# A change to a kernel

A Trainium2 kernel in raw Bass. Each change is traced through the code before it is run; then its result is given, and at the end why.

## The inputs

The reference program's inputs, by name, type and shape:

~~~text
x: float32 [2048, 128]
adj: int32 [2048, 2048]
L0_gnn_W_heads: float32 [8, 128, 128]
L0_gnn_a1: float32 [8, 128]
L0_gnn_a2: float32 [8, 128]
L0_gnn_W_out: float32 [1024, 128]
L0_gnn_b_out: float32 [128]
L1_gnn_W: float32 [128, 128]
L1_gnn_r: float32 [256, 1]
L2_gnn_W: float32 [128, 128]
L2_gnn_a: float32 [256, 1]
L3_gnn_W: float32 [128, 128]
L3_gnn_a: float32 [256, 1]
~~~

## The kernel

This version passes the check below. Parts that the changes do not touch are left out, as marked.

~~~python
import concourse.bass as bass
from concourse import mybir
from contextlib import ExitStack
def gat_stack(nc, x, adj_t, w0, w0_t, a0, w_out, b_out, w1_t, w1, r1, w2, w2_t, av2, w3, w3_t, av3, out):
    fp32, bf16, i32 = mybir.dt.float32, mybir.dt.bfloat16, mybir.dt.int32
    ALU, ACT, AX = mybir.AluOpType, mybir.ActivationFunctionType, mybir.AxisListType
    N, D = x.shape
    H = w0.shape[0]
    P = 128
    NT = N // P
    CH = N // 2
    NK = CH // P
    VW = D + 1
    RING = 8
    PER_BANK = 512 // VW
    NB = -(-NK // PER_BANK)
# ... lines 17 to 23 left out
    ALPHA, EPS = 0.2, 1e-5
    PARTS = (((0, 4), (4, 4)), ((0, 4), (4, 2)), ((6, 2),))
# ... lines 26 to 28 left out
    with ctx:
        def sb(name, shape, dt=fp32):
            return ctx.enter_context(nc.sbuf_tensor(name, shape, dt))
        def sem(name):
            return ctx.enter_context(nc.semaphore(name))
        adjT = sb("adjT", [P, NT, N], bf16)
        stage = sb("stage", [P, STAGE, CH], i32)
        probs = sb("probs", [P, RING, CH])
        rho = sb("rho", [P, N])
        rho_rows = sb("rho_rows", [H, N])
        V = sb("V", [P, NT, VW])
        X = sb("X", [P, NT, D])
# ... lines 41 to 48 left out
        s2_all = sb("s2_all", [P, NT, H])
# ... lines 50 to 61 left out
        ident_neg = sb("ident_neg", [P, P])
# ... lines 63 to 68 left out
        cmax = sb("cmax", [P, H])
        scores = sb("scores", [P, NT])
        late_max = sb("late_max", [P, 1])
        late_part = sb("late_part", [P, 1])
        neg_c = sb("neg_c", [P, 2])
# ... lines 74 to 80 stand in the diff
        v_all = sb("v_all", [P, H, NT])
        t_now = sb("t_now", [P, NT])
        v_now = sb("v_now", [P, NT])
        den = sb("den", [P, 4, NK])
# ... lines 85 to 87 left out
        acc = ctx.enter_context(nc.psum_tensor("acc", [P, 2, NB, 512], fp32))
        side = ctx.enter_context(nc.psum_tensor("side", [P, 2, 512], fp32))
        score_bank = acc[:, 0, 2, :]
        CT, CC, CW = 264, 396, 480
        FT, FC = 140, 270
        first_scores = acc[:, 1, 2, :]
        idle_first = first_scores[:, 300:300 + P]
        first_banks = [side[:, 0, :], side[:, 1, :], acc[:, 1, 0, :], acc[:, 1, 1, :]]
        first_xn = [xn, rows[:, 0, :, :]]
        spare_bank, max_bank = acc[:, 0, 2, 0:2 * P], acc[:, 0, 2, 2 * P:3 * P]
        x_in = [sem(f"x_in{c}") for c in range(2)]
        w0_in = sem("w0_in")
        w0t_in = sem("w0t_in")
        w_in = sem("w_in")
# ... lines 102 to 113 left out
        first_v = sem("first_v")
        first_half = sem("first_half")
        first_copied = sem("first_copied")
# ... lines 117 to 126 left out
        cmaxT_psum = sem("cmaxT_psum")
# ... lines 128 to 130 left out
        tv_ready = sem("tv_ready")
        s1_psum = sem("s1_psum")
        neg_c_ready = sem("neg_c_ready")
        rho_ready = sem("rho_ready")
# ... lines 135 to 142 left out
        probs_ready = sem("probs_ready")
# ... lines 144 to 146 left out
        rows_ready = sem("rows_ready")
# ... lines 148 to 175 left out
        ident_neg_zero = sem("ident_neg_zero")
        ident_neg_ready = sem("ident_neg_ready")
        late_rho_ready = sem("late_rho_ready")
        late_t_ready = sem("late_t_ready")
# ... lines 180 to 185 stand in the diff
        fill_made = sem("fill_made")
        fill_added = sem("fill_added")
        x_shifted = sem("x_shifted")
        out_done = sem("out_done")
# ... lines 190 to 194 left out
        def first_group(t):
            b, g = t // PER_BANK, t % PER_BANK
            return acc[:, b // NB, b % NB, g * MW:(g + 1) * MW]
        V_odd = stage[:, :, :].rearrange("p s c -> p (s c)")[:, 0:NT * VW].bitcast(fp32).rearrange("p (t w) -> p t w", t=NT)
        V_of = [V, V_odd]
# ... lines 200 to 223 left out
        def slot_of(n, p, j):
            at = (j % 4) * width(p) if p == 2 else 0
            return probs[:, slot_no(n, p, j) % RING, at:at + width(p)]
        @block.sync
        def _(sp):
            for c in range(2):
                sp.dma_start(X[:, c * NK:(c + 1) * NK, :], x_v[:, c * NK:(c + 1) * NK, :]).then_inc(x_in[c], 16)
# ... lines 231 to 234 left out
            for n in range(2 * NT):
# ... lines 236 to 238 left out
                sp.dma_start(stage[:, n % STAGE, :], adj_t[j * P:(j + 1) * P, c * CH:(c + 1) * CH]).then_inc(adj_in[n % STAGE], 16)
            for p in range(3):
                t0, t1 = tiles_of(p)[0], tiles_of(p)[-1] + 1
                sp.wait_ge(x_written, chunk_no(4, p))
                sp.dma_start(out_v[:, t0:t1, :], X[:, t0:t1, :]).then_inc(out_done, 16)
            sp.wait_ge(out_done, 48)
        @block.gpsimd
        def _(pool):
# ... lines 247 to 250 left out
            nc.gpsimd.memset(ident_neg[:, :], 0.0).then_inc(ident_neg_zero, 1)
            pool.wait_ge(ident_neg_zero, 1)
            nc.gpsimd.affine_select(out=ident_neg[:, :], in_=ident_neg[:, :], compare_op=ALU.not_equal, fill=-(1 - ALPHA),
                                    base=0, pattern=[[-1, P]], channel_multiplier=1).then_inc(ident_neg_ready, 1)
# ... lines 255 to 261 left out
            for l, a in enumerate((r1, av2, av3)):
                pool.dma_start(aL_sb[:, l, :], a).then_inc(w_in, 16)
            pool.dma_start(bias_rep[:, :], b_out.rearrange("(o d) -> o d", o=1).to_broadcast([P, D])).then_inc(w_in, 16)
            pool.dma_start(Wout[:, :, :], w_out.rearrange("(h d) o -> d h o", h=H)).then_inc(w_in, 16)
            def load_rho(h, c):
                pool.dma_start(rho[:, c * CH:(c + 1) * CH],
                               rho_dram[bass.ds(h, 1), c * CH:(c + 1) * CH].to_broadcast([P, CH])).then_inc(rho_in[c], 16)
            for i, c in enumerate((1, 0)):
                pool.wait_ge(rho_ready, 2 * i + 4)
                pool.dma_start(rho_dram[:, c * CH:(c + 1) * CH], rho_rows[:, c * CH:(c + 1) * CH]).then_inc(rho_stored, 16)
# ... lines 272 to 274 left out
            with pool.Fori(0, H - 1) as h:
                for c in range(2):
                    pool.wait_ge(probs_ready, h * (2 * NT) + (c + 1) * NT)
                    load_rho(h + 1, c)
        @block.tensor
        def _(pe):
# ... lines 281 to 299 left out
            def project(q, g, w, before=None):
                if g >= 2:
                    pe.wait_ge(v_ready, q * 4 + g - 1)
                elif before is not None:
                    pe.wait_ge(x_added, before + g)
                for k in range(4):
                    j = 4 * g + k
                    last = nc.tensor.matmul(side[:, g % 2, k * D:(k + 1) * D], hT[:, j * P:(j + 1) * P], w,
                                            start=True, stop=True)
# ... lines 309 to 315 stand in the diff
            def keep_warm(count, where):
                for k in range(count):
                    nc.tensor.matmul(where, ident[:, :], ident[:, :], start=True, stop=True)
            def mean_rows(m, w, heads, sem_free, value):
                pe.wait_ge(hmean_ready, m)
                if heads > 1:
                    pe.wait_ge(w0_in, 16)
                pe.wait_ge(sem_free, value)
                cols = min(512, heads * D)
                for k in range(heads * D // cols):
                    last = nc.tensor.matmul(side[:, k, 0:cols], hmean[:, 1:2].to_broadcast([P, P]),
                                            w[:, k * cols:(k + 1) * cols], start=True, stop=True)
                last.then_inc(meanw_psum, 1)
            def unit(u, c, q, asides=()):
# ... lines 330 to 346 stand in the diff
                    last.then_inc(summed, 1)
                    for at, work in asides:
                        if at == j:
                            work()
            def late_unit(n, p, asides):
                c, v = half_of(p), V_of[n % 2]
# ... lines 353 to 366 stand in the diff
                                                skip_group_check=True)
                        if k == groups(p)[-1]:
                            last.then_inc(summed, 1)
                        if i == len(groups(p)) // 2 - 1 and (j, 0) in asides:
# ... lines 371 to 373 left out
            def transpose_rows(p, i, reader, value):
                first, count = PARTS[p][i]
# ... lines 376 to 378 left out
                for k in range(count):
                    last = nc.tensor.transpose(bank[:, k * P:(k + 1) * P], rows[:, 0, first + k, :], ident[:, :])
                last.then_inc(late_hp_psum, 1)
            def project_rows(p, i):
                first, count = PARTS[p][i]
                pe.wait_ge(late_hp_ready, chunk_no(1, p, i))
                for k in range(count):
                    last = nc.tensor.matmul(chunk_bank(p, i)[:, k * D:(k + 1) * D], hpT[:, first + k, :],
                                            Wout[:, H - 1, :], start=True, stop=True)
                last.then_inc(late_proj_psum, 1)
            def transpose_normed(n, p, i, reader, value):
                first, count = PARTS[p][i]
# ... lines 391 to 396 left out
                for k in range(count):
                    last = nc.tensor.transpose(chunk_bank(p, i)[:, k * P:(k + 1) * P], xn[:, first + k, :], ident[:, :])
                last.then_inc(hT_psum, 1)
            def late_wh(n, p, i):
                first, count = PARTS[p][i]
# ... lines 402 to 405 left out
                for k in range(first, first + count):
# ... lines 407 to 410 left out
            def late_s1(n, k, reader, value):
                to = acc[:, 0, k, :] if k < 2 else side[:, k % 2, :]
                pe.wait_ge(reader, value)
                nc.tensor.matmul(to, waL[:, n - 1, 0:1].to_broadcast([P, P]), hT[:, k * 512:(k + 1) * 512],
                                 start=True, stop=True).then_inc(late_s1_psum, 1)
            def spread_late_max(n):
                pe.wait_ge(late_max_ready, n)
                if n == 1:
                    pe.wait_ge(ident_neg_ready, 1)
                nc.tensor.matmul(max_bank, late_max[:, 0:1].to_broadcast([P, P]), ident_neg[:, :],
# ... lines 421 to 436 left out
            keep_warm(WARM_START[0], idle_first)
            pe.wait_ge(w0t_in, 32)
            for h in range(H):
                last = nc.tensor.matmul(score_bank[:, CW + 2 * h:CW + 2 * h + 2], W0t[:, h, :], a0_sb[:, h, :],
# ... lines 441 to 447 left out
            keep_warm(WARM_START[1], idle_first)
            wa1 = wa0[:, 0, :]
            wa_head = wa0[:, 0, 0:1].to_broadcast([P, P])
            keep_warm(WARM_START[1], idle_first)
# ... lines 452 to 455 left out
            first_spread_max()
            s1(1, wa_head, side[:, 1, :])
            def rows_of_heads(c):
# ... lines 459 to 465 stand in the diff
            pe.wait_ge(w_in, 11 * 16)
            with pe.Fori(0, H - 1) as h:
                w = head_of(W0, h + 1)
                unit(2 * h + 1, 1, h, aside(2 * h, h, head_of(Wout, h), 1) + (
# ... lines 470 to 473 left out
                unit(2 * h + 2, 0, h + 1, aside(2 * h + 1, h + 1, head_of(Wout, h), 0))
# ... lines 475 to 509 left out
            for n in range(1, 4):
                rest_of_scores(n)
                late_unit(n, 0, {} if n == 1 else
                          {(7, 1): lambda: mean_rows(n, WL[:, n - 1, 0:D], 1, late_rho_ready, 4 * n)})
                if n < 3:
                    bank_free = (late_rho_ready, 4 * n) if n == 1 else (meanw_ready, n)
                    late_unit(n, 1, {(13, 0): lambda: transpose_normed(n + 1, 0, 0, *bank_free),
                                     (14, 0): lambda: transpose_normed(n + 1, 0, 1, late_rho_ready, 4 * n),
# ... lines 518 to 523 left out
        def _(act):
            def cast(n0, n1):
                for n in range(n0, n1):
                    c, j = n // NT, n % NT
                    act.wait_ge(adj_in[n % STAGE], 16 * (n // STAGE + 1))
                    nc.scalar.activation(adjT[:, j, c * CH:(c + 1) * CH], stage[:, n % STAGE, :], ACT.Sign).then_inc(adj_ready, 1)
            def first_inverse_root():
                act.wait_ge(eps_ready, 1)
                act.wait_ge(var_ready, 1)
                nc.scalar.activation(nwt[:, 2, :], mv[:, :, 1], ACT.Ln, bias=eps_col[:, 0:1]).then_inc(log_ready, 1)
                act.wait_ge(log_ready, 1)
                nc.scalar.activation(nwt[:, 0, :], nwt[:, 2, :], ACT.Exp, scale=-0.5).then_inc(root_ready, 1)
            def first_transposed():
                act.wait_ge(rstd_ready, 1)
                for r in range(4):
                    for k in range(2, 4):
                        at = 4 * r + k
                        last = nc.scalar.activation(first_xn[r // 2][:, at % NK, :], X[:, at, :], ACT.Identity,
                                                    bias=nwt[:, 3, at:at + 1], scale=nwt[:, 0, at:at + 1])
# ... lines 543 to 546 left out
                                         accum_out=hsum[:, r:r + 1]).then_inc(first_hT_act, 1)
            def first_copy_wh(b):
                act.wait_ge(first_wh, b + 1)
                ins = nc.scalar.activation(V[:, PER_BANK * b:PER_BANK * (b + 1), 0:D],
# ... lines 551 to 570 stand in the diff
                                         bias=bias[:, 0:1], scale=-(1 - ALPHA)).then_inc(rho_ready, 1)
            def scale_v(q):
                for g in range(4):
                    act.wait_ge(wh_psum, (q - 1) * 4 + g + 1)
                    nc.scalar.activation(V[:, 4 * g:4 * g + 4, D], v_now[:, 4 * g:4 * g + 4], ACT.Copy)
                    for k in range(4):
                        last = nc.scalar.activation(V[:, 4 * g + k, 0:D], side[:, g % 2, k * D:(k + 1) * D], ACT.Copy,
                                                    scale=v_now[:, 4 * g + k:4 * g + k + 1])
                    last.then_inc(v_ready, 1)
            def copy_mean(m, heads):
                act.wait_ge(meanw_psum, m)
                cols = min(512, heads * D)
                for k in range(heads * D // cols):
                    last = nc.scalar.activation(mean_w[:, k * cols:(k + 1) * cols], side[:, k, 0:cols], ACT.Copy)
                last.then_inc(meanw_ready, 1)
                act.wait_ge(meanw_ready, m)
            def take_mean(w, count):
                nc.scalar.activation(mean_now[:, :], w, ACT.Copy).then_inc(mean_now_ready, 1)
                act.wait_ge(mean_now_ready, count)
            def fill_rows(c):
                for k in range(NK):
                    ins = nc.scalar.activation(fill[:, k, :], mean_now[:, :], ACT.Copy, scale=empty[:, c, k:k + 1])
                    if k % 4 == 3:
                        ins.then_inc(fill_ready, 1)
            def nonlinear(u, func):
                for b in range(2):
                    act.wait_ge(rows_ready, 2 * u + b + 2)
                    nc.scalar.activation(rows[:, 1, 4 * b:4 * b + 4, :], rows[:, 0, 4 * b:4 * b + 4, :],
                                         func).then_inc(act_ready, 1)
            def move_blocks(u):
                act.wait_ge(elu_ready, u + 1)
                for a in range(0, P, Q):
                    for b in range(0, D, Q):
                        last = nc.scalar.activation(hpT[b:b + Q, :, a:a + Q], rows[a:a + Q, 1, :, b:b + Q], ACT.Copy)
# ... lines 605 to 608 left out
            def next_head(h):
                nonlinear(2 * h, ACT.Exp)
                move_blocks(2 * h)
                nc.scalar.activation(v_now[:, :], v_all[:, bass.ds(h + 1, 1), :].rearrange("p a t -> p (a t)"),
                                     ACT.Copy).then_inc(tv_ready, 1)
                act.wait_ge(tv_ready, h + 3)
                scale_v(h + 1)
                fill_for(2 * h + 1, 1)
                nonlinear(2 * h + 1, ACT.Exp)
# ... lines 618 to 622 left out
            wa_scores = score_bank[:, CW:CW + 2 * H].rearrange("p (h s) -> p s h", s=2)
            nc.scalar.activation(W0s[:, D:MW], wa_scores[:, 1, :], ACT.Copy)
            nc.scalar.activation(wa0[:, :, :], wa_scores, ACT.Copy).then_inc(wa_ready, 1)
            first_transposed()
            for b in range(NB):
# ... lines 628 to 641 stand in the diff
            rho_exp(2, 1, H)
            cast(8, 12)
            first_scale_v(3)
            cast(12, 15)
            rho_exp(4, 0, H)
            cast(15, 22)
            copy_mean(1, H)
            take_mean(mean_w[:, 0:D], 1)
            cast(22, NT + 12)
            fill_for(0, 0)
            cast(NT + 12, 2 * NT)
# ... lines 653 to 656 left out
            def take_later_vectors():
                act.wait_ge(waL_psum, 1)
                nc.scalar.activation(WL[:, 0:3, D], side[:, 0, 1:6:2], ACT.Copy)
                nc.scalar.activation(waL[:, 0:3, :], side[:, 0, 0:6].rearrange("p (l s) -> p l s", l=3), ACT.Copy).then_inc(waL_ready, 1)
            def fill_of(c, done, value):
                act.wait_ge(done, value)
                for k in range(NK):
                    last = nc.scalar.activation(fill[:, k, :], mean_now[:, :], ACT.Copy, scale=empty[:, c, k:k + 1])
                last.then_inc(late_fill, 1)
            def late_exp_rows(n, p, i):
                first, count = PARTS[p][i]
                act.wait_ge(late_rows, rows_no(n, p, i))
                nc.scalar.activation(rows[:, 1, first:first + count, :], rows[:, 0, first:first + count, :],
                                     ACT.Exp).then_inc(late_exp, 1)
            def late_copy_rows(p, i):
                first, count = PARTS[p][i]
                act.wait_ge(late_hp_psum, chunk_no(1, p, i))
                nc.scalar.activation(hpT[:, first:first + count, :],
                                     chunk_bank(p, i)[:, 0:count * P].rearrange("p (k i) -> p k i", k=count),
                                     ACT.Copy).then_inc(late_hp_ready, 1)
            def nonlinear_late(n, p):
# ... lines 678 to 680 left out
                for first, count in PARTS[p]:
                    for k in range(first, first + count):
                        scale = late_den[:, c, 2, k:k + 1]
                        last = nc.scalar.activation(rows[:, 1, k, :], group(c, k)[:, 0:D], ACT.Gelu if n == 2 else ACT.Exp,
                                                    scale=scale)
                        if n > 2:
                            last = nc.scalar.activation(rows[:, 0, k, :], group(c, k)[:, 0:D], ACT.Relu, scale=scale)
                    last.then_inc(late_exp, 1)
            def late_inverse_root(n, p):
# ... lines 690 to 692 left out
                nc.scalar.activation(nwt[:, 2, t0:t1], mv[:, t0:t1, 1], ACT.Ln, bias=eps_col[:, 0:1]).then_inc(late_log, 1)
                act.wait_ge(late_log, number)
                nc.scalar.activation(nwt[:, 0, t0:t1], nwt[:, 2, t0:t1], ACT.Exp, scale=-0.5).then_inc(late_root, 1)
            def late_normed(n, p, parts=(0, 1)):
# ... lines 697 to 700 left out
                for i in parts:
                    first, count = PARTS[p][i]
                    for k in range(first + NORM_DVE[p][i], first + count):
                        t = half_of(p) * NK + k
                        last = nc.scalar.activation(xn[:, k, :], X[:, t, :], ACT.Identity, bias=nwt[:, 3, t:t + 1],
                                                    scale=nwt[:, 0, t:t + 1])
                    last.then_inc(norm_act, 1)
            def late_relu(n, p, i):
                first, count = PARTS[p][i]
                at = (half_of(p) * NK + first) * P
                act.wait_ge(hT_psum, chunk_no(n, p, i))
                nc.scalar.activation(hT[:, at:at + count * P], chunk_bank(p, i)[:, 0:count * P], ACT.Relu,
                                     accum_out=hsum[:, FIRST[p] + i:FIRST[p] + i + 1]).then_inc(hT_ready, 1)
            def keep_wh(n):
                act.wait_ge(late_wh_psum, stage_no(n, 0))
                v = V_of[n % 2]
                for b in range(NB):
                    m = min(PER_BANK, NK - b * PER_BANK)
                    last = nc.scalar.activation(v[:, b * PER_BANK:b * PER_BANK + m, :],
                                                acc[:, 0, b, 0:m * VW].rearrange("p (k v) -> p k v", k=m), ACT.Copy)
                last.then_inc(wh_kept, 1)
            def keep_s1(n, k):
                if n > 1 and k == 0:
                    act.wait_ge(probs_ready, tile_no(n - 1, 0, NT - 1) + 1)
                act.wait_ge(late_s1_psum, 4 * (n - 1) + k + 1)
                nc.scalar.activation(rho[:, k * 512:(k + 1) * 512], acc[:, 0, k, :], ACT.Copy).then_inc(s1_kept, 1)
            def late_rho(n, k):
                to = rho[:, k * 512:(k + 1) * 512]
                if k < 2:
                    act.wait_ge(s1_kept, 2 * n - 1 + k)
                    s1_rows = to
                else:
                    act.wait_ge(late_s1_psum, 4 * (n - 1) + k + 1)
                    s1_rows = side[:, k % 2, :]
                nc.scalar.activation(to, s1_rows, ACT.Exp, bias=neg_c[:, 0:1], scale=-(1 - ALPHA)).then_inc(late_rho_ready, 1)
            def scale_late_v(n, first, end):
                v = V_of[n % 2]
                for t in range(first, end):
                    wh = v[:, t, 0:D] if t < NK else group(1, t - NK)[:, 0:D]
                    last = nc.scalar.activation(v[:, t, 0:D], wh, ACT.Copy, scale=v[:, t, D:D + 1])
                last.then_inc(late_v_ready, 1)
            def late_factors(n):
                act.wait_ge(late_c_ready, 2 * n - 1)
                nc.scalar.activation(t_now[:, :], scores[:, :], ACT.Exp, bias=neg_c[:, 0:1], scale=1 - ALPHA).then_inc(late_t_ready, 1)
# ... lines 745 to 753 stand in the diff
                scale_late_v(n, 12, 16)
                late_rho(n, 2)
                late_rho(n, 3)
            def late_mean(n):
                act.wait_ge(meanw_psum, n)
                nc.scalar.activation(elu_mean[:, 0, :], side[:, 0, 0:D], ACT.Exp)
                nc.scalar.activation(elu_mean[:, 1, :], side[:, 0, 0:D], ACT.Relu).then_inc(mean_kept, 1)
                nc.scalar.activation(mean_now[:, :], side[:, 0, 0:D], ACT.Copy).then_inc(meanw_ready, 1)
                act.wait_ge(elu_mean_ready, n - 1)
                for k in range(NK):
                    last = nc.scalar.activation(fill[:, k, :], elu_mean[:, 0, :], ACT.Identity, bias=minus_one[:, 0:1],
                                                scale=empty[:, 0, k:k + 1])
                last.then_inc(fill_made, 1)
                act.wait_ge(norm_dve, 3 * n)
                for q in (2, 3):
                    at = X[:, 4 * q:4 * q + 4, :]
                    last = nc.scalar.activation(at, at, ACT.Identity, bias=minus_one[:, 0:1])
# ... lines 771 to 773 left out
            act.wait_ge(rows_ready, 4 * H - 3)
# ... lines 775 to 841 left out
        def _(dve):
            steps = [0]
            base = [0]
            def link(ins):
                steps[0] += 1
                ins.then_inc(dve_step, 1)
                dve.wait_ge(dve_step, base[0] + steps[0])
            def first_norm():
                for c in range(2):
                    dve.wait_ge(x_in[c], 16)
                    for k in range(c * NK, (c + 1) * NK):
                        last = nc.vector.bn_stats(stats[:, k, :], X[:, k, :])
                    link(last)
# ... lines 855 to 860 left out
                link(nc.vector.scalar_tensor_tensor(s, y, -0.5, y, ALU.mult, ALU.mult))
                link(nc.vector.scalar_tensor_tensor(s, mv[:, :, 1], EPS, s, ALU.add, ALU.mult))
                link(nc.vector.scalar_tensor_tensor(y, s, 1.5, y, ALU.add, ALU.mult))
                nc.vector.scalar_tensor_tensor(m, mv[:, :, 0], -1.0, y, ALU.mult, ALU.mult).then_inc(rstd_ready, 1)
                for r in range(4):
                    for k in range(2):
                        at = 4 * r + k
                        ins = nc.vector.tensor_scalar(first_xn[r // 2][:, at % NK, :], X[:, at, :], mv[:, at, 0:1],
                                                      nwt[:, 0, at:at + 1], ALU.subtract, ALU.mult)
# ... lines 870 to 874 left out
            def first_center():
                dve.wait_ge(first_copied, NB)
                nc.vector.tensor_copy(s2_all[:, 0:NB * PER_BANK, :].rearrange("p (b g) h -> p b g h", g=PER_BANK),
                                      acc[:, 0, :, 0:PER_BANK * MW].rearrange("p b (g m) -> p b g m", m=MW)[:, :, :, D:MW])
                dve.wait_ge(first_wh, 2 * NB)
                nc.vector.tensor_copy(s2_all[:, NB * PER_BANK:NT - 1, :].rearrange("p (b g) h -> p b g h", g=PER_BANK),
                                      acc[:, 1, 0:2, 0:PER_BANK * MW].rearrange("p b (g m) -> p b g m", m=MW)[:, :, :, D:MW])
# ... lines 882 to 894 stand in the diff
                full = NK // PER_BANK
                nc.vector.tensor_copy(to[:, 0:full * PER_BANK].rearrange("p (b g) -> p b g", g=PER_BANK),
                                      acc[:, c, 0:full, D:D + PER_BANK * VW - D:VW])
                link(nc.vector.tensor_copy(to[:, full * PER_BANK:NK],
                                           acc[:, c, full, D:D + (NK - full * PER_BANK - 1) * VW + 1:VW]))
            def mean(n, m):
                if n == 0:
                    dve.wait_ge(first_hT_act, 2)
                    dve.wait_ge(first_hT_dve, 2)
                    link(nc.vector.tensor_reduce(hsum[:, 0:4:2], hT[:, :].rearrange("p (r i) -> p r i", r=4)[:, 0:4:2, :],
                                                 AX.X, ALU.add))
                else:
                    dve.wait_ge(hT_ready, chunk_no(n, 2))
                link(nc.vector.tensor_reduce(hmean[:, 0:1], hsum[:, 0:4 if n == 0 else CHUNKS], AX.X, ALU.add))
                nc.vector.tensor_scalar(hmean[:, 1:2], hmean[:, 0:1], 1.0 / N, None, ALU.mult).then_inc(hmean_ready, 1)
            def unit(u, c, before=None, asides=(), t_now=t_now):
                for j in range(NT):
                    if before is not None:
# ... lines 913 to 925 stand in the diff
                    for at, work in asides:
                        if at == j:
                            work()
            def denominators(u, c, guard=True, store=False):
# ... lines 930 to 933 left out
                if guard:
                    link(nc.vector.scalar_tensor_tensor(den[:, 2, :], den[:, 0, :], 0.0, den[:, 0, :], ALU.is_equal, ALU.add))
                nc.vector.reciprocal(den[:, 3, :], den[:, 2 if guard else 0, :]).then_inc(rden_ready, 1)
                dve.wait_ge(rden_ready, u + 1)
            def divide(u, c, f):
                for k in range(NK):
                    if f is not None:
                        if k % 4 == 0:
                            dve.wait_ge(fill_ready, 2 * f + k // 4 + 1)
                        ins = nc.vector.scalar_tensor_tensor(rows[:, 0, k, :], group(c, k)[:, 0:D], den[:, 3, k:k + 1],
                                                             fill[:, k, :], ALU.mult, ALU.add)
                    else:
                        ins = nc.vector.tensor_scalar(rows[:, 0, k, :], group(c, k)[:, 0:D], den[:, 3, k:k + 1], None, ALU.mult)
                    if k % 4 == 3:
                        ins.then_inc(rows_ready, 1)
            def elu(u, transposed=True):
                dve.wait_ge(act_ready, 2 * u + 2)
                link(nc.vector.tensor_scalar(rows[:, 1, :, :], rows[:, 1, :, :], 1.0, 1.0, ALU.min, ALU.subtract))
                last = nc.vector.scalar_tensor_tensor(rows[:, 0, :, :], rows[:, 0, :, :], 0.0, rows[:, 1, :, :],
                                                      ALU.max, ALU.add)
                if transposed:
                    link(last)
# ... lines 956 to 958 left out
            def add_projection(u, c):
                for b in range(2):
                    dve.wait_ge(proj_psum, 2 * u + b + 1)
                    at = X[:, c * NK + 4 * b:c * NK + 4 * b + 4, :]
                    nc.vector.tensor_tensor(at, at, side[:, b, :].rearrange("p (k d) -> p k d", k=4), ALU.add).then_inc(x_added, 1)
            def head0_asides(u, c, store=True):
                return ((DEN_AT, lambda: denominators(u, c, store=store)),
                        (DEN_AT + 1, lambda: divide(u, c, u)),
                        (DEN_AT + 3, lambda: elu(u, store)),
# ... lines 968 to 977 stand in the diff
                        dve.wait_ge(rho_in[1], (h + 1) * 16)
                    elif j == 0 and not isinstance(h, int):
                        dve.wait_ge(rho_in[0], h * 16)
                    if blocks:
                        dve.wait_ge(adj_ready, c * NT + j + 1)
                return before
            def add_bias():
                dve.wait_ge(w_in, 11 * 16)
# ... lines 986 to 993 stand in the diff
                base[0] = h * PER + outside
                unit(2 * h + 1, 1, rho_and_adj(h, 1, True), head0_asides(2 * h, 0))
                dve.wait_ge(probs_ready, (2 * h + 2) * NT)
                link(nc.vector.tensor_copy(t_now[:, :], t_all[:, bass.ds(h + 1, 1), :].rearrange("p a t -> p (a t)")))
                unit(2 * h + 2, 0, rho_and_adj(h + 1, 0, False), head0_asides(2 * h + 1, 1))
# ... lines 999 to 1001 left out
            def late_probs(n, p, j, first, end):
                at = tiles_of(p)[0] * P
                return nc.vector.scalar_tensor_tensor(slot_of(n, p, j)[:, first:end], rho[:, at + first:at + end], t_now[:, j:j + 1],
                                                      adjT[:, j, at + first:at + end], ALU.max, ALU.min)
            def tiles(n, p, first, end):
                for j in range(first, end):
                    if n == 0 and p == 1 and j == 0:
                        dve.wait_ge(rho_in[1], H * 16)
                    if n > 0 and p == 1 and j == 0:
                        dve.wait_ge(late_rho_ready, 4 * n)
# ... lines 1012 to 1020 stand in the diff
                    else:
                        late_probs(n, p, j, 0, width(p)).then_inc(probs_ready, 1)
            def late_denominators(n, p):
# ... lines 1024 to 1039 left out
                if n != 2:
                    link(last)
# ... lines 1042 to 1044 left out
            def late_divide(n, p, i):
                first, count = PARTS[p][i]
# ... lines 1047 to 1054 left out
                for k in range(first, first + count):
                    last = nc.vector.scalar_tensor_tensor(rows[:, 0, k, :], group(c, k)[:, 0:D], late_den[:, c, 2, k:k + 1],
                                                          fill[:, k, :], ALU.mult, ALU.add)
                last.then_inc(late_rows, 1)
            def late_elu_rows(p, i):
                first, count = PARTS[p][i]
                linear, exps = (rows[:, a, first:first + count, :] for a in range(2))
                dve.wait_ge(late_exp, chunk_no(1, p, i))
                link(nc.vector.tensor_scalar(exps, exps, 1.0, 1.0, ALU.min, ALU.subtract))
                nc.vector.scalar_tensor_tensor(linear, linear, 0.0, exps, ALU.max, ALU.add).then_inc(late_elu, 1)
            def x_and_rows(p, i):
                first, count = PARTS[p][i]
                t = half_of(p) * NK + first
                return X[:, t:t + count, :], rows[:, 0, first:first + count, :], rows[:, 1, first:first + count, :], count
            def add_linear(n, p, i):
                at, linear, exps, count = x_and_rows(p, i)
# ... lines 1071 to 1077 left out
            def add_to_x(n, p, i):
                at, linear, exps, count = x_and_rows(p, i)
# ... lines 1080 to 1102 left out
            def late_scale(n, p):
# ... lines 1104 to 1106 left out
                if n == 2:
                    dve.wait_ge(late_var, stage_no(n, p))
                    link(nc.vector.tensor_scalar(v, mv[:, t0:t1, 1], EPS, None, ALU.add))
                    link(nc.vector.tensor_scalar(seed[:, t0:t1], v.bitcast(i32), -0.5, 1597463007.0, ALU.mult, ALU.add))
                    g = seed[:, t0:t1].bitcast(fp32)
                    for it in range(3):
                        link(nc.vector.scalar_tensor_tensor(s, g, -0.5, g, ALU.mult, ALU.mult))
                        link(nc.vector.tensor_tensor(s, s, v, ALU.mult))
                        link(nc.vector.scalar_tensor_tensor(y, s, 1.5, g, ALU.add, ALU.mult))
                        g = y
                else:
                    dve.wait_ge(late_root, root_no(n, p))
                    link(nc.vector.scalar_tensor_tensor(s, y, -0.5, y, ALU.mult, ALU.mult))
                    link(nc.vector.scalar_tensor_tensor(s, mv[:, t0:t1, 1], EPS, s, ALU.add, ALU.mult))
                    link(nc.vector.scalar_tensor_tensor(y, s, 1.5, y, ALU.add, ALU.mult))
                if p < 2:
                    nc.vector.scalar_tensor_tensor(m, mv[:, t0:t1, 0], -1.0, y, ALU.mult, ALU.mult).then_inc(late_rstd, 1)
            def late_norm(n, p):
                if p == 1:
                    dve.wait_ge(hT_psum, chunk_no(n, 1, 0) - 1)
                for i, (first, count) in enumerate(PARTS[p]):
                    for k in range(first, first + NORM_DVE[p][i]):
                        t = NK + k
                        last = nc.vector.tensor_scalar(xn[:, k, :], X[:, t, :], mv[:, t, 0:1], nwt[:, 0, t:t + 1],
                                                       ALU.subtract, ALU.mult)
                    last.then_inc(norm_dve, 1)
            def take_scores(n, p):
                whole = 2 * PER_BANK
                if p == 0:
                    dve.wait_ge(wh_kept, n)
                    nc.vector.tensor_copy(scores[:, 0:NK], V_of[n % 2][:, 0:NK, D])
                    return
                dve.wait_ge(late_wh_psum, stage_no(n, p))
                if p == 1:
                    link(nc.vector.tensor_copy(scores[:, NK:NK + whole].rearrange("p (b g) -> p b g", g=PER_BANK),
                                               acc[:, 1, 0:2, D:D + PER_BANK * VW - D:VW]))
                    link(nc.vector.tensor_reduce(late_part[:, :], scores[:, 0:NK + whole], AX.X, ALU.max))
                else:
                    nc.vector.scalar_tensor_tensor(late_max[:, :], acc[:, 1, 2, D:D + 1], acc[:, 1, 2, VW + D:VW + D + 1],
                                                   late_part[:, :], ALU.max, ALU.max).then_inc(late_max_ready, 1)
                    link(nc.vector.tensor_copy(scores[:, NK + whole:NT], acc[:, 1, 2, D:D + (NK - whole - 1) * VW + 1:VW]))
            def late_center(n):
                dve.wait_ge(late_maxT_psum, n)
# ... lines 1150 to 1155 stand in the diff
                nc.vector.tensor_scalar(elu_mean[:, 0, :], elu_mean[:, 0, :], 1.0, None, ALU.subtract).then_inc(elu_mean_ready, 1)
            def add_fill(n):
                dve.wait_ge(fill_made, n - 1)
                nc.vector.tensor_tensor(X[:, 0:NK, :], X[:, 0:NK, :], fill[:, :, :], ALU.add).then_inc(fill_added, 1)
# ... lines 1160 to 1191 left out
            for n in range(1, 4):
# ... lines 1193 to 1196 left out
                if n > 1:
                    mean(n, n)
# ... lines 1199 to 1304 left out
~~~

## The check

Each version is built for the chip and then run in the instruction-level simulator with its race detector on. The run must end, and the outputs must be finite and agree with the reference within bounds. A version can fail by a data race, a semaphore race, a deadlock, NaN or inf, wrong values, a read of memory that it has not written, or a refusal by the build. The simulator fills memory that was never written with NaN and refuses most reads of bytes that still belong to an earlier tile.

## Change 1, to the kernel above

~~~diff
--- before.py
+++ after.py
@@ -74,7 +74,7 @@
         minus_one = sb("minus_one", [P, 1])
         c_row = sb("c_row", [H, 1])
         neg_c_row = sb("neg_c_row", [H, 1])
-        neg_c_rep = sb("neg_c_rep", [P, 1])
+        neg_c_rep = sb("neg_c_rep", [P, 2])
         c_rep = sb("c_rep", [P, H])
         d_all = sb("d_all", [P, H, NT])
         t_all = sb("t_all", [P, H, NT])
@@ -180,6 +180,10 @@
         late_vexp_ready = sem("late_vexp_ready")
         late_v_ready = sem("late_v_ready")
         late_half = sem("late_half")
+        late_v0_ready = sem("late_v0_ready")
+        first_vexp = sem("first_vexp")
+        first_t_ready = sem("first_t_ready")
+        first_maxT_psum = sem("first_maxT_psum")
         wh_kept = sem("wh_kept")
         mean_kept = sem("mean_kept")
         elu_mean_ready = sem("elu_mean_ready")
@@ -309,7 +313,11 @@
                 last.then_inc(wh_psum, 1)
             def first_spread_max():
                 pe.wait_ge(cmax_ready, 1)
+                pe.wait_ge(ident_neg_ready, 1)
+                nc.tensor.matmul(idle_first, cmax[:, 0:1].to_broadcast([P, P]), ident_neg[:, :],
+                                 start=True, stop=True).then_inc(first_maxT_psum, 1)
                 nc.tensor.transpose(first_scores[0:H, FT:FT + P], cmax[:, :], ident[:, :]).then_inc(cmaxT_psum, 1)
+            def spread_max_of_heads():
                 pe.wait_ge(c_row_ready, 1)
                 nc.tensor.matmul(first_scores[:, FC:FC + H], c_row[:, 0:1].to_broadcast([H, P]), ident[0:H, 0:H],
                                  start=True, stop=True).then_inc(c_psum, 1)
@@ -330,17 +338,18 @@
                 for j in range(NT):
                     if j == 0 and not (isinstance(u, int) and u == 0):
                         pe.wait_ge(rows_ready, 2 * u - 1)
-                    first = j == 0 and isinstance(u, int) and u == 0
-                    if first:
+                    first = j < 2 and isinstance(u, int) and u == 0
+                    if first and j == 0:
                         pe.wait_ge(first_v, 1)
-                        pe.wait_ge(first_half, 1)
                     elif c == 0 and (j % 4 == 0 or isinstance(u, int) and u == 0 and j == 1):
                         pe.wait_ge(v_ready, q * 4 + j // 4 + 1)
-                    if not first:
+                    if first:
+                        pe.wait_ge(first_half, j + 1)
+                    else:
                         pe.wait_ge(probs_ready, u * NT + j + 1)
                     for k in range(NK):
                         if first and k == NK // 2:
-                            pe.wait_ge(probs_ready, 1)
+                            pe.wait_ge(probs_ready, j + 1)
                         last = nc.tensor.matmul(group(c, k), probs[:, j % RING, k * P:(k + 1) * P], V[:, j, :],
                                                 start=(j == 0 and k % PER_BANK == 0), stop=(j == NT - 1),
                                                 skip_group_check=True)
@@ -353,14 +362,16 @@
                 for j in range(NT):
                     if j == 0 and n == 0 and p == 1:
                         pe.wait_ge(rows_ready, 4 * H - 3)
-                    if p == 0 and j in (0, 1, 4, 8, 12):
-                        pe.wait_ge(late_v_ready, 5 * (n - 1) + (0, 1, 4, 8, 12).index(j) + 1)
                     if p == 0 and j == 0:
-                        pe.wait_ge(late_half, n)
+                        pe.wait_ge(late_v0_ready, n)
+                    elif p == 0 and j in (1, 4, 8, 12):
+                        pe.wait_ge(late_v_ready, 4 * (n - 1) + (1, 4, 8, 12).index(j) + 1)
+                    if p == 0 and j < 2:
+                        pe.wait_ge(late_half, 2 * n - 1 + j)
                     else:
                         pe.wait_ge(probs_ready, tile_no(n, p, j) + 1)
                     for i, k in enumerate(groups(p)):
-                        if p == 0 and j == 0 and k == NK // 2:
+                        if p == 0 and j < 2 and k == NK // 2:
                             pe.wait_ge(probs_ready, tile_no(n, p, j) + 1)
                         last = nc.tensor.matmul(group(c, k), slot_of(n, p, j)[:, i * P:(i + 1) * P], v[:, j, :],
                                                 start=(j == 0 and k % PER_BANK == 0), stop=(j == NT - 1),
@@ -459,7 +470,7 @@
                 pe.wait_ge(rho_ready, 4 - 2 * c)
                 for k in range(2):
                     s1(2 * c + k, wa1, side[:, k, :])
-            unit(0, 0, 0, ((1, lambda: rows_of_heads(1)), (7, lambda: rows_of_heads(0)),
+            unit(0, 0, 0, ((1, spread_max_of_heads), (1, lambda: rows_of_heads(1)), (7, lambda: rows_of_heads(0)),
                            (14, lambda: mean_rows(1, W0[:, :, :].rearrange("p h d -> p (h d)"), H, rho_ready, 6)),
                            ))
             pe.wait_ge(meanw_ready, 1)
@@ -551,20 +562,21 @@
                                            acc[:, 0, b, 0:PER_BANK * MW].rearrange("p (g m) -> p g m", m=MW)[:, :, 0:D], ACT.Copy)
                 ins.then_inc(first_copied, 1)
             def first_scale_v(g):
-                for t in range(4 * g, 4 * g + 4):
+                for t in range(max(4 * g, 1), 4 * g + 4):
                     where = V[:, t, 0:D] if t < NK + 1 else first_group(t)[:, 0:D]
-                    last = nc.scalar.activation(V[:, t, 0:D], where, ACT.Copy, scale=v_all[:, 0, t:t + 1])
-                    if t == 0:
-                        last.then_inc(first_v, 1)
-                        rho_exp(0, 0, 1, (1,))
+                    last = nc.scalar.activation(V[:, t, 0:D], where, ACT.Copy, scale=V[:, t, D:D + 1])
                 last.then_inc(v_ready, 1)
+            def first_factors():
+                act.wait_ge(neg_c_ready, 2)
+                nc.scalar.activation(V[:, :, D], s2_all[:, :, 0], ACT.Exp, bias=neg_c_rep[:, 1:2], scale=ALPHA).then_inc(first_vexp, 1)
+                nc.scalar.activation(t_now[:, :], s2_all[:, :, 0], ACT.Exp, bias=neg_c_rep[:, 0:1], scale=1 - ALPHA).then_inc(first_t_ready, 1)
             def factors():
                 act.wait_ge(d_ready, 1)
                 nc.scalar.activation(t_all[:, :, :], d_all[:, :, :], ACT.Exp, scale=1 - ALPHA).then_inc(tv_ready, 1)
                 nc.scalar.activation(v_all[:, :, :], d_all[:, :, :], ACT.Exp, scale=ALPHA).then_inc(tv_ready, 1)
             def rho_exp(count, c, heads, which=(0, 1)):
                 r_buf, bias = (rho_rows, neg_c_row) if heads > 1 else (rho, neg_c_rep)
-                act.wait_ge(neg_c_ready, 1 if heads > 1 else 2)
+                act.wait_ge(neg_c_ready, 3 if heads > 1 else 1)
                 for k in (2 * c + i for i in which):
                     act.wait_ge(s1_psum, count + k % 2 + 1)
                     nc.scalar.activation(r_buf[:, k * 512:(k + 1) * 512], side[0:H if heads > 1 else P, k % 2, :], ACT.Exp,
@@ -628,14 +640,15 @@
                 if b < 2:
                     cast(b, b + 1)
                 first_copy_wh(b)
-            cast(2, 4)
+            cast(2, 3)
             rho_exp(0, 0, 1, (0,))
+            first_factors()
+            rho_exp(0, 0, 1, (1,))
+            act.wait_ge(first_copied, NB)
+            act.wait_ge(first_vexp, 1)
+            first_scale_v(0)
+            cast(3, 6)
             factors()
-            act.wait_ge(tv_ready, 2)
-            nc.scalar.activation(V[:, :, D], v_all[:, 0, :], ACT.Copy)
-            act.wait_ge(first_copied, NB)
-            first_scale_v(0)
-            cast(4, 6)
             first_scale_v(1)
             cast(6, 8)
             first_scale_v(2)
@@ -745,9 +758,8 @@
                 act.wait_ge(late_c_ready, 2 * n)
                 nc.scalar.activation(V_of[n % 2][:, :, D], scores[:, :], ACT.Exp, bias=neg_c[:, 1:2], scale=ALPHA).then_inc(late_vexp_ready, 1)
                 late_rho(n, 0)
+                late_rho(n, 1)
                 act.wait_ge(late_vexp_ready, n)
-                scale_late_v(n, 0, 1)
-                late_rho(n, 1)
                 scale_late_v(n, 1, 4)
                 scale_late_v(n, 4, 8)
                 scale_late_v(n, 8, 12)
@@ -882,13 +894,21 @@
                 link(nc.vector.tensor_copy(s2_all[:, NT - 1, :], first_scores[:, D:MW]))
                 s2 = s2_all[:, :, :].rearrange("p t h -> p h t")
                 nc.vector.tensor_reduce(cmax[:, :], s2, AX.X, ALU.max).then_inc(cmax_ready, 1)
+                dve.wait_ge(first_maxT_psum, 1)
+                nc.vector.tensor_reduce(neg_c_rep[:, 0:1], idle_first, AX.X, ALU.min).then_inc(neg_c_ready, 1)
+                dve.wait_ge(neg_c_ready, 1)
+                nc.vector.tensor_scalar(neg_c_rep[:, 1:2], neg_c_rep[:, 0:1], ALPHA / (1 - ALPHA), None, ALU.mult).then_inc(neg_c_ready, 1)
                 dve.wait_ge(cmaxT_psum, 1)
                 nc.vector.tensor_reduce(c_row[:, :], first_scores[0:H, FT:FT + P], AX.X, ALU.max).then_inc(c_row_ready, 1)
                 dve.wait_ge(c_row_ready, 1)
                 nc.vector.tensor_scalar(neg_c_row[:, :], c_row[:, :], -(1 - ALPHA), None, ALU.mult).then_inc(neg_c_ready, 1)
+                dve.wait_ge(first_copied, 1)
+                dve.wait_ge(first_vexp, 1)
+                nc.vector.tensor_scalar(V[:, 0, 0:D], V[:, 0, 0:D], V[:, 0, D:D + 1], None, ALU.mult).then_inc(first_v, 1)
+            def center_of_heads():
                 dve.wait_ge(c_psum, 1)
-                nc.vector.tensor_scalar(neg_c_rep[:, :], first_scores[:, FC:FC + 1], -(1 - ALPHA), None, ALU.mult).then_inc(neg_c_ready, 1)
                 link(nc.vector.tensor_copy(c_rep[:, :], first_scores[:, FC:FC + H]))
+                s2 = s2_all[:, :, :].rearrange("p t h -> p h t")
                 nc.vector.tensor_tensor(d_all[:, :, :], s2, c_rep[:, :].rearrange("p (h t) -> p h t", t=1)
                                         .to_broadcast([P, H, NT]), ALU.subtract).then_inc(d_ready, 1)
             def last_columns(to, c):
@@ -913,13 +933,14 @@
                         before(j)
                     if not (isinstance(u, int) and u * NT + j < RING):
                         dve.wait_ge(summed, u * NT + j - RING + 1)
-                    if j == 0 and isinstance(u, int) and u == 0:
-                        dve.wait_ge(rho_ready, 1)
-                        nc.vector.scalar_tensor_tensor(probs[:, 0, 0:512], rho[:, 0:512], t_now[:, 0:1], adjT[:, 0, 0:512],
-                                                       ALU.max, ALU.min).then_inc(first_half, 1)
-                        dve.wait_ge(rho_ready, 2)
-                        nc.vector.scalar_tensor_tensor(probs[:, 0, 512:CH], rho[:, 512:CH], t_now[:, 0:1], adjT[:, 0, 512:CH],
-                                                       ALU.max, ALU.min).then_inc(probs_ready, 1)
+                    if j < 2 and isinstance(u, int) and u == 0:
+                        if j == 0:
+                            dve.wait_ge(first_t_ready, 1)
+                        for k, done in enumerate((first_half, probs_ready)):
+                            dve.wait_ge(rho_ready, k + 1)
+                            at = slice(k * 512, (k + 1) * 512)
+                            nc.vector.scalar_tensor_tensor(probs[:, j, at], rho[:, at], t_now[:, j:j + 1], adjT[:, j, at],
+                                                           ALU.max, ALU.min).then_inc(done, 1)
                         continue
                     nc.vector.scalar_tensor_tensor(probs[:, j % RING, :], rho[:, c * CH:(c + 1) * CH], t_now[:, j:j + 1],
                                                    adjT[:, j, c * CH:(c + 1) * CH], ALU.max, ALU.min).then_inc(probs_ready, 1)
@@ -968,10 +989,6 @@
                         (15, lambda: add_projection(u, c)))
             first_norm()
             first_center()
-            dve.wait_ge(tv_ready, 1)
-            def first_t():
-                nc.vector.tensor_copy(t_now[:, :], t_all[:, 0, :]).then_inc(rows_ready, 1)
-                dve.wait_ge(rows_ready, 1)
             def rho_and_adj(h, c, blocks):
                 def before(j):
                     if j == 0 and c == 1:
@@ -986,8 +1003,8 @@
                 nc.vector.tensor_tensor(X[:, :, :], X[:, :, :], bias_rep[:, :].rearrange("p (a d) -> p a d", a=1)
                                         .to_broadcast([P, NT, D]), ALU.add).then_inc(x_added, 1)
                 dve.wait_ge(x_added, 1)
-            unit(0, 0, rho_and_adj(0, 0, True), ((6, lambda: mean(0, 1)), (12, add_bias),
-                                                   (15, first_t)), t_all[:, 0, :])
+            unit(0, 0, rho_and_adj(0, 0, True), ((3, center_of_heads), (6, lambda: mean(0, 1)), (12, add_bias)))
+            dve.wait_ge(tv_ready, 2)
             PER = 1 + 2 * 4
             outside, steps[0] = steps[0], 0
             with dve.Fori(0, H - 1) as h:
@@ -1012,9 +1029,10 @@
                     if p < 2 or j % 4 == 0:
                         before = slot_no(n, p, j) - RING
                         dve.wait_ge(summed, last_in_slot.get(before, before) + 1)
-                    if p == 0 and j == 0:
-                        dve.wait_ge(late_t_ready, n)
-                        dve.wait_ge(late_rho_ready, 4 * n - 3)
+                    if p == 0 and j < 2:
+                        if j == 0:
+                            dve.wait_ge(late_t_ready, n)
+                            dve.wait_ge(late_rho_ready, 4 * n - 3)
                         late_probs(n, p, j, 0, CH // 2).then_inc(late_half, 1)
                         dve.wait_ge(late_rho_ready, 4 * n - 2)
                         late_probs(n, p, j, CH // 2, CH).then_inc(probs_ready, 1)
@@ -1150,6 +1168,9 @@
                 nc.vector.tensor_reduce(neg_c[:, 0:1], max_bank, AX.X, ALU.min).then_inc(late_c_ready, 1)
                 dve.wait_ge(late_c_ready, 2 * n - 1)
                 nc.vector.tensor_scalar(neg_c[:, 1:2], neg_c[:, 0:1], ALPHA / (1 - ALPHA), None, ALU.mult).then_inc(late_c_ready, 1)
+                dve.wait_ge(late_vexp_ready, n)
+                v0 = V_of[n % 2][:, 0, :]
+                nc.vector.tensor_scalar(v0[:, 0:D], v0[:, 0:D], v0[:, D:D + 1], None, ALU.mult).then_inc(late_v0_ready, 1)
             def mean_elu(n):
                 dve.wait_ge(mean_kept, n - 1)
                 link(nc.vector.scalar_tensor_tensor(elu_mean[:, 0, :], elu_mean[:, 0, :], 1.0, elu_mean[:, 1, :], ALU.min, ALU.add))
~~~

### Trace

1. Hunks in order.
- `neg_c_rep` grows from [P, 1] to [P, 2] (4 bytes per partition).
- Four semaphores are new: `late_v0_ready`, `first_vexp`, `first_t_ready`, `first_maxT_psum`.
- PE `first_spread_max`: a new matmul goes into `idle_first` (bank `acc[:, 1, 2]`). The head spread moves to `spread_max_of_heads`.
- PE `unit`: tiles 0 and 1 of unit 0 come in halves, on `first_half` and `probs_ready`.
- PE `late_unit`: waits on `late_v0_ready`, on `late_v_ready` at 4 per layer, and on `late_half` at 2 per layer.
- The asides of PE `unit(0, ...)` gain `spread_max_of_heads` at j = 1.
- ACT: `first_scale_v`, `first_factors`, new `neg_c_ready` counts and a new prologue order.
- ACT late: `scale_late_v(n, 0, 1)` is gone and `late_rho(n, 1)` moves up.
- DVE `first_center` splits, and `V[:, 0, 0:D]` is scaled there.
- DVE `unit`: half tiles for j < 2.
- DVE: `first_t` is removed, along with its `rows_ready` increment and wait, and the `tv_ready` wait moves.
- DVE `unit(0, ...)`: asides at 3, 6 and 12, with the default `t_now`.
- DVE `tiles`: halves for j < 2. `late_center` gains the `v0` scaling.

2. New constants. `ident_neg` holds -(1-ALPHA) = -0.8 on its diagonal, so the matmul gives -0.8·cmax[n] in column n of every row. The minimum over columns is -0.8c. Column 1 is that times 0.2/0.8, which is -0.2c. Then `V[:, :, D]` = exp(0.2·s2 - 0.2c) and `t_now` = exp(0.8·s2 - 0.8c), equal to the former exp(ALPHA·d) and exp((1-ALPHA)·d). `ident_neg_ready` is waited on before the first use. The values close.

3. `neg_c_ready`. DVE raises it to 1 (column 0), 2 (column 1) and 3 (`neg_c_row`). ACT waits for 1 before the one-head rho, 2 in `first_factors` and 3 for eight heads. One engine makes all the increments in chained order, so the counts close.

4. Bank `acc[:, 1, 2]`. PE issues the matmul with `.then_inc(first_maxT_psum, 1)` and at once the `transpose` into `first_scores[0:H, FT:FT + P]`, columns 140 to 267. DVE then reads `idle_first`, columns 300 to 427. Do bytes overlap? No. But partitions 0 to 7 of the transpose lie in quadrant 0 of the same bank that DVE reads, and no wait holds the transpose until the reduce has finished. The Trainium skill's PSUM page says a TensorE write and a VectorE read on one bank and quadrant at the same time raise a collision, even at disjoint columns. The reduce may also start after the short transpose has landed. This is a possible fault that depends on timing, and it stays open.

5. Tile 0 of V. DVE waits `first_copied` 1 and `first_vexp` 1, then scales `V[:, 0, 0:D]` and raises `first_v`. ACT's `first_scale_v(0)` starts at t = 1, so the bytes are disjoint, and it waits on `first_vexp` itself. PE waits `first_v` at j = 0 and `v_ready` 1 at j = 1. Closed.

6. Half tiles of unit 0. DVE gives `first_half` 1, `probs_ready` 1, `first_half` 2, `probs_ready` 2. PE waits `first_half` j + 1, then `probs_ready` j + 1 at k = 4. `first_t_ready` covers `t_now`. Closed.

7. Heads' centre. PE's aside at j = 1 waits `c_row_ready`, raised in `first_center` before unit 0, and raises `c_psum`. DVE's aside at j = 3 waits on it. PE needs only tiles 0 and 1 by then. `d_ready` releases `factors()`. ACT's `cast(3, 6)` stands before `factors()`, and DVE at j = 3 needs only adjacency tile 3. No cycle here.

8. Late counts. `late_v_ready` now rises at ends 4, 8, 12 and 16: four per n. PE's 4(n-1) + 1..4 matches. `late_half` rises twice per n, against the wait 2n - 1 + j. `late_center` waits `late_vexp_ready` n, which ACT raises after `late_c_ready` 2n. ACT needs nothing from the new instruction first, so this closes.

9. The removed block. `first_t` held `nc.vector.tensor_copy(t_now[:, :], t_all[:, 0, :]).then_inc(rows_ready, 1)`. Its data role is taken by `first_factors`. Is its increment replaced? No added line raises `rows_ready`; the other printed source is `divide`, with `if k % 4 == 3: ins.then_inc(rows_ready, 1)`, twice per unit.

10. The remaining waits on `rows_ready`, unchanged:
- PE `unit`: `pe.wait_ge(rows_ready, 2 * u - 1)`.
- ACT `nonlinear`: `act.wait_ge(rows_ready, 2 * u + b + 2)`.
- PE and ACT late: `4 * H - 3`.

Before the change the count after `divide(u)` half b was 1 + 2u + b + 1 = 2u + b + 2, exactly the ACT wait. If H = 8, the loop divides units 0 to 13, giving 28, plus 1 = 29 = 4H - 3. In general it is 4(H - 1) + 1 = 4H - 3. The constants therefore include the one from `first_t`. Could a left-out line supply an extra increment? The exact agreement of these waits with the former count leaves no room for one, and left-out lines are unchanged.

11. First trip, h = 0, after the change. DVE enters `unit(1, 1, ..., head0_asides(0, 0))`. PE at unit 1, j = 0 waits `rows_ready` 1. DVE can make 8 tiles of unit 1 before it needs `summed` 17. If DEN_AT + 1 is 8 or more, DVE waits on PE and PE on DVE. The value of DEN_AT is left out, so take the kinder case: `divide(0)` runs and `rows_ready` becomes 2. PE goes on.

12. ACT in `next_head(0)` runs `nonlinear(0, ACT.Exp)`. b = 0 waits 2, met, and `act_ready` becomes 1. b = 1 waits 3. The next increment belongs to `divide(1)`, in the asides of DVE's unit 2. DVE at aside DEN_AT + 3 of unit 1 runs `elu(0)`: `dve.wait_ge(act_ready, 2 * u + 2)`, that is 2. It holds 1. DVE waits on ACT for `act_ready` 2, and ACT waits on DVE for `rows_ready` 3. DVE takes its stream in order, so unit 2 is never reached. A cycle holds on every schedule, whatever DEN_AT is.

13. Weighing. The lost `rows_ready` increment stops head 0 with certainty. The same-bank neighbour of step 4 comes earlier in the run but needs an overlap in time. The certain one ranks first: the forecast is a hang of ACT at `rows_ready` 3 and DVE at `act_ready` 2, with PE stalling soon after for want of tiles.

Verdict before the run: it deadlocks (chance of passing: 3 in 100).

### Result

The version failed with a data race.

~~~text
PsumBankConflict: PSUM bank conflict (core 0): DVE READ(acc) and the earlier PE WRITE(acc) both use PSUM bank 5, partitions 0-31, and nothing orders them: the earlier instruction is PE instruction #67 and engine DVE is only synchronized with PE instructions through #66.
Prior Instruction I-270 :  PE Matmult out=[dt.float32@acc_set+2700:[[3072, 8], [1, 128]]] in=[dt.float32@ident_set:[[128, 128], [1, 128]], dt.float32@cmax_set:[[8, 128], [1, 8]]] start_tensor_calc=True stop_tensor_calc=True is_transpose=True tile_size=(128, 32) tile_position=(0, 0)  update:S[cmaxT_psum]++1
Current Instruction I-3056 : DVE TensorReduce wait:S[first_maxT_psum]>=1 out=[dt.float32@neg_c_rep_set:[[2, 128], [1, 1]]] in=[dt.float32@acc_set+2860:[[3072, 128], [1, 128]]] op=AluOpType.min axis=AxisListType.X  update:S[neg_c_ready]++1
~~~

## Trying a fix

Step 4 found it: PE #67, the `cmaxT_psum` transpose, follows the #66 that DVE's `first_maxT_psum` wait covers; both use bank 5, partitions 0-31. Issuing the transpose first covers both. Steps 9-12's lost `rows_ready` increment also needs replacing; the last score read can carry it.

~~~diff
--- before.py
+++ after.py
@@ -315,7 +315,7 @@
                 pe.wait_ge(cmax_ready, 1)
                 pe.wait_ge(ident_neg_ready, 1)
+                nc.tensor.transpose(first_scores[0:H, FT:FT + P], cmax[:, :], ident[:, :]).then_inc(cmaxT_psum, 1)
                 nc.tensor.matmul(idle_first, cmax[:, 0:1].to_broadcast([P, P]), ident_neg[:, :],
                                  start=True, stop=True).then_inc(first_maxT_psum, 1)
-                nc.tensor.transpose(first_scores[0:H, FT:FT + P], cmax[:, :], ident[:, :]).then_inc(cmaxT_psum, 1)
             def spread_max_of_heads():
                 pe.wait_ge(c_row_ready, 1)
@@ -908,5 +908,6 @@
             def center_of_heads():
                 dve.wait_ge(c_psum, 1)
-                link(nc.vector.tensor_copy(c_rep[:, :], first_scores[:, FC:FC + H]))
+                nc.vector.tensor_copy(c_rep[:, :], first_scores[:, FC:FC + H]).then_inc(rows_ready, 1)
+                dve.wait_ge(rows_ready, 1)
                 s2 = s2_all[:, :, :].rearrange("p t h -> p h t")
                 nc.vector.tensor_tensor(d_all[:, :, :], s2, c_rep[:, :].rearrange("p (h t) -> p h t", t=1)
~~~

DVE's wait now covers both PE writes, and the next printed write to bank 5 waits for `c_row_ready`. The `c_rep` copy restores `rows_ready` 1 before unit 1, so `divide(0)` reaches 2 and 3 as ACT expects. Its own wait replaces `link`; `outside` shrinks by one with `steps`, and `PER` is untouched. The main risk is a left-out line that still counts `late_v_ready` by five per layer or assumes the former step total. Chance of passing: 77 in 100.

The patched version passed the check.

The run confirms that both faults are gone in the simulator; the patched version was not run on a chip. The new PE order cures the conflict: the transpose and the `idle_first` reduce can no longer overlap. The restored `rows_ready` count was not tested alone, so the hang without it stays a recount. The named risk over `late_v_ready` was a guess at left-out lines, and it did not show.

## Why change 1 failed

The deciding rule is in the Trainium skill's PSUM page: engines are kept apart by bank and quadrant, not by address. Before the change, the transpose was the one PE write that DVE's `cmaxT_psum` wait had to cover, and the head spread after it waited for `c_row_ready`, so reads and writes took turns.

The second rule is that a removed increment must be replaced or every wait that counts it lowered. `first_t` used to supply that one.

On a chip an overlap in time would raise PSUM_COLLISION and may return wrong data for the maximum, by that page. Whether the short transpose would overlap the reduce is not run.

The trace in hindsight. Step 13 went wrong. Step 4 had found the exact pair, then called it "a possible fault that depends on timing", and step 13 ranked it below the hang because it "needs an overlap in time". That assumed that the checker needs a real overlap. It objects when nothing orders the two accesses, whatever the timing. The reduce also runs in `first_center`, before any unit, so it is met before the place of the hang.

The hang of steps 9 to 12 was not run. Its recount stands: `divide` gives 28 by the end of the loop against `4 * H - 3` = 29 for H = 8. The patched version avoids it: `.then_inc(rows_ready, 1)` in `center_of_heads` puts the lost increment back.

To carry over. When an access to PSUM is added or moved, check that waits order it, directly or through others, against each access by another engine to the same bank and quadrant, even at disjoint columns. Here, as long as the two shared a bank and quadrant, either the reader's wait had to cover the later write, or the later write had to wait for the reader.
